# A change to a kernel

A Trainium2 kernel in raw Bass. Each change is traced through the code before it is run; then its result is given, and at the end why.

## The inputs

From the reference program:

~~~python
kernel_name = 'mk_adj_preln_d2_adj_r2_f3b90c'
~~~

The reference program's inputs, by name, type and shape:

~~~text
x: float32 [8192, 128]
adj: float32 [8192, 8192]
L0_gnn_weight: float32 [128, 128]
L0_gnn_att_weight: float32 [4, 64]
L1_gnn_W_msg: float32 [128, 128]
L1_gnn_b_msg: float32 [128]
L1_gnn_W_ih: float32 [384, 128]
L1_gnn_W_hh: float32 [384, 128]
L1_gnn_b_ih: float32 [384]
L1_gnn_b_hh: float32 [384]
~~~

## The kernel

This version passes the check below. Parts that the changes do not touch are left out, as marked.

~~~python
from contextlib import ExitStack
import numpy as np
import concourse.bass as bass
from concourse import mybir
F32 = mybir.dt.float32
BF16 = mybir.dt.bfloat16
I32 = mybir.dt.int32
ALU = mybir.AluOpType
ACT = mybir.ActivationFunctionType
AX = mybir.AxisListType
P = 128
N, D = 8192, 128
H = 4
F = D // H
T = N // P
G = 4
NG = T // G
# ... lines 18 to 20 left out
SLOTS = 4
# ... lines 22 to 25 left out
LAST = N - (BITS - 1) * WORDS
CUT = (0, BITS // 2 * WORDS, N)
PIECE = CUT[1]
SEG = [(0, HALF // 2), (HALF // 2, HALF)]
CAND = 4 * 8
LEVELS = 3
# ... lines 32 to 38 stand in the diff
TW = D + H
assert WORDS <= 1 << IBITS and BITS + IBITS <= 24 and WORDS == 2 * HALF and 0 < LAST <= WORDS
def gat_gru_kernel(nc, x, adj, weight, att, W_msg, b_msg, W_ih, W_hh, b_ih, b_hh, out):
    ctx = ExitStack()
    with ctx:
        def sb(name, shape, dt=F32):
            return ctx.enter_context(nc.sbuf_tensor(name, shape, dt))
        def sem(name):
            return ctx.enter_context(nc.semaphore(name))
        wh_table = nc.dram_tensor("wh_table", [N, TW], F32, kind="Internal").ap()
        g_table = nc.dram_tensor("g_table", [N, D], F32, kind="Internal").ap()
        adj_values = adj.rearrange("i (j o) -> (i j) o", o=1)
        x_rows = x.rearrange("(t p) d -> p t d", p=P)
# ... lines 52 to 54 left out
        x1 = sb("x1", [P, T, D])
        rs1 = sb("rs1", [P, T])
        nmr1 = sb("nmr1", [P, T])
        nbr_idx = sb("nbr_idx", [P, T, 3], I32)
# ... lines 59 to 74 left out
        a_blk = sb("a_blk", [P, 2 * H])
# ... lines 76 to 80 left out
        adj_in = sb("adj_in", [P, SLOTS, PIECE])
        ind = sb("ind", [P, 2, N], BF16)
# ... lines 83 to 91 left out
        nbr = sb("nbr", [P, G, K])
        first2 = sb("first2", [P, G, 2])
# ... lines 94 to 100 left out
        edge_j = sb("edge_j", [P, G])
        idx = sb("idx", [P, G, 3], I32)
# ... lines 103 to 107 left out
        checks = sb("checks", [P, 4, NG])
# ... lines 109 to 114 left out
        valid3 = sb("valid3", [P, 2, G, 3])
# ... lines 116 to 118 left out
        rows_in = sb("rows_in", [P, 2, G, 3, TW])
        vals_in = sb("vals_in", [P, 2, G, 3])
# ... lines 121 to 152 left out
        hsum = sb("hsum", [P, NG])
        hbar = sb("hbar", [P, 1])
        hbar_b = sb("hbar_b", [P, P])
        bias_in = sb("bias_in", [P, 7])
# ... lines 157 to 174 left out
        start = rows_in[0:96].rearrange("p a g k c -> p (a g k c)")
        b_raw = start[:, 0:6 * D]
        b_all = start[:, 6 * D:11 * D]
# ... lines 178 to 182 left out
        adj_row = adj_in[:, 0:2, :].rearrange("p s c -> p (s c)")[:, 0:N]
# ... lines 184 to 205 left out
        ps_recv = ps_small[:, 16:16 + G * K].rearrange("p (g k) -> p g k", g=G)
        ps_pm = ps_small[:, 96:96 + G * 2 * H].rearrange("p (g k) -> p g k", g=G)
        ps_c = ps_small[:, 160:160 + G * KR * (H + 1)].rearrange("p (g k c) -> p g k c", g=G, k=KR)
# ... lines 209 to 214 stand in the diff
        const_done = sem("const_done")
        var_done = sem("var_done")
        sd_done = sem("sd_done")
# ... lines 218 to 222 left out
        hT_done = sem("hT_done")
# ... lines 224 to 230 left out
        ind_done = sem("ind_done")
# ... lines 232 to 248 left out
        agg_mm = sem("agg_mm")
# ... lines 250 to 311 left out
        def tiles(t0, n=G):
            return bass.ds(t0, n)
# ... lines 314 to 326 stand in the diff
            body(2, 0, "ctb")
            body(3, 1, "ctbg")
            with eng.Fori(2, NG // 2) as i:
                body(i * 2, 0, "ctbg")
                body(i * 2 + 1, 1, "ctbg")
            body(NG, 0, "tbg")
            body(NG + 1, 1, "bg")
            body(NG + 2, 0, "g")
        with nc.Block() as block:
            @block.sync
            def _(sp):
# ... lines 338 to 354 stand in the diff
                        load(i * 2 + 2 + n // 2, n % 2, n)
            @block.gpsimd
# ... lines 357 to 366 stand in the diff
                    for t in range(G):
                        for k in range(3):
                            nc.gpsimd.indirect_dma_start(
                                out=rows_in[:, par, t, k, :], out_offset=None, in_=wh_table,
                                in_offset=bass.IndirectOffsetOnAxis(ap=idx[:, t, k:k + 1], axis=0),
                            ).then_inc(gathered[par], 16)
                            nc.gpsimd.indirect_dma_start(
                                out=vals_in[:, par, t, k:k + 1], out_offset=None, in_=adj_values,
                                in_offset=bass.IndirectOffsetOnAxis(ap=val_idx[:, t, k:k + 1], axis=0),
                            ).then_inc(gathered[par], 16)
                def store(q, par):
                    pool.wait_ge(table_rows, q + 1)
                    pool.dma_start(wh_rows[:, tiles(q * G), :], t_buf[:, par]).then_inc(table_out[par], 16)
                with pool.Fori(0, NG // 2) as i:
                    store(i * 2, 0)
                    store(i * 2 + 1, 1)
                for par in range(2):
                    pool.wait_ge(table_out[par], 16 * (NG // 2))
                gather(0, 0)
                gather(1, 1)
                with pool.Fori(1, NG // 2) as i:
                    for par in range(2):
                        pool.wait_ge(agg_mm, i * 2 + par - 1)
                        gather(par, i * 2 + par)
            @block.scalar
            def _(act):
                act.dma_start(wx[:, 0:D], weight).then_inc(w_in, 16)
# ... lines 394 to 404 stand in the diff
                        .then_inc(sd_done, 1)
                def turned0(q):
# ... lines 407 to 409 left out
                    nc.scalar.activation(hT[:, q % 2].rearrange("p g d -> p (g d)"), ps[:, turn_bank(q), :], ACT.Relu,
                                         accum_out=hsum[:, q:q + 1]).then_inc(hT_done, 1)
                def indicate(s, t, half):
                    tile = s * G + t
                    slot = (2 * t + half) % SLOTS
                    if not isinstance(tile, int) or tile >= 2:
                        act.wait_ge(pack_done, tile - 1)
                    act.wait_ge(adj_sem[slot], (s * 2 + (2 * t + half) // SLOTS + 1) * 16)
                    a, b = CUT[half], CUT[half + 1]
                    nc.scalar.activation(ind[:, t % 2, a:b], adj_in[:, slot, 0:b - a].bitcast(I32), ACT.Relu, bias=1.0, scale=-1.0,
                                         accum_out=empty[:, bass.ds(tile * 2 + half, 1)]).then_inc(ind_done, 1)
                def h2_rows(s):
                    act.wait_ge(ln2_done, s + 1)
                    for t in range(G):
                        ins = nc.scalar.activation(h2[:, t, :],
                                                   tile_of(x1, s * G + t),
                                                   ACT.Relu, bias=nmr1[:, tiles(s * G + t, 1)], scale=rs1[:, tiles(s * G + t, 1)])
# ... lines 427 to 430 left out
                def message_out(s, par):
                    act.wait_ge(g_mm, s + 1)
                    if not isinstance(s, int) or s >= 2:
# ... lines 434 to 436 left out
                    act.dma_start(g_rows[:, tiles(s * G), :], g_buf[:, par, :, 0:D]).then_inc(g_out[par], 16)
# ... lines 438 to 452 left out
                def body(s, par, do):
                    def scan(t, half):
# ... lines 455 to 464 stand in the diff
                        scan(1, 0)
                    if "g" in do:
                        deviation(s - 3)
                    if "c" in do:
                        scan(1, 1)
                    if "g" in do:
                        h2_rows(s - 3)
                    if "c" in do:
                        scan(2, 0)
                    if "g" in do:
                        h2_columns(s - 3)
                    if "t" in do:
                        received(s - 1)
                    if "c" in do:
                        scan(2, 1)
                    if "g" in do:
                        message_out(s - 3, 1 - par)
                    if "c" in do:
                        scan(3, 0)
                    if "b" in do:
                        spread(s - 2)
                    if "c" in do:
                        scan(3, 1)
                    if "b" in do:
                        exps(s - 2)
                schedule(act, body)
            @block.tensor
            def _(pe):
                pe.wait_ge(const_done, 2)
                pe.wait_ge(w_in, W_DMAS * 16)
                nc.tensor.transpose(ps[:, 5, 0:P], wx[:, 0:D], ident[:]).then_inc(wtr_done, 1)
# ... lines 496 to 508 stand in the diff
                def project(q):
                    pe.wait_ge(hT_done, q + 1)
# ... lines 511 to 516 left out
                def mean_row():
                    pe.wait_ge(hbar_done, 1)
                    pe.wait_ge(table_rows, NG)
                    nc.tensor.matmul(ps[:, 5, 0:D], hbar_b[:], wx[:, 0:D], start=True, stop=True).then_inc(whbar_mm, 1)
                def pack(s, t):
                    tile = s * G + t
                    for half in range(2):
                        pe.wait_ge(ind_done, tile * 2 + half + 1)
                        if half == 0 and (not isinstance(tile, int) or tile >= 2):
                            pe.wait_ge(seg_done, tile - 1)
                        for u in range(2):
# ... lines 528 to 530 left out
                            for b in range(half * (BITS // 2), (half + 1) * (BITS // 2)):
                                c0 = b * WORDS + u * HALF
                                w = min(HALF, N - c0)
# ... lines 534 to 537 left out
                        if isinstance(s, int) and s < 2:
                            m = tile * 2 + half
                            for q in units(m):
# ... lines 541 to 547 stand in the diff
                    if busy:
                        pe.wait_ge(recv_done, s + 2)
                    for t in range(G):
# ... lines 551 to 568 left out
                def aggregate(s, par):
                    pe.wait_ge(weighted, s + 1)
                    for t in range(G):
                        o = ps[:, 5 + t // 2, (t % 2) * TW:(t % 2 + 1) * TW]
                        nc.tensor.matmul(o, ident[:], rows_in[:, par, t, 0, :], start=True, stop=False)
                        nc.tensor.matmul(o, ident[:], rows_in[:, par, t, 1, :], start=False, stop=False)
                        ins = nc.tensor.matmul(o, ownT[:, par, t, :], rows_in[:, par, t, 2, :], start=False, stop=True)
                    ins.then_inc(agg_mm, 1)
                def message_columns(s):
                    pe.wait_ge(h2_done, s + 1)
                    if not isinstance(s, int) or s >= 1:
# ... lines 580 to 588 left out
                def body(s, par, do):
                    if "g" in do:
                        aggregate(s - 3, 1 - par)
                    if "c" in do:
                        pack(s, 0)
                    if "t" in do:
                        list_places(s - 1, "g" in do)
                    if "c" in do:
                        pack(s, 1)
                    if "g" in do:
                        message_columns(s - 3)
                    if "t" in do:
                        send_lists(s - 1, 1 - par)
                    if "g" in do:
                        message_rows(s - 3)
                    if "c" in do:
                        pack(s, 2)
                    if "b" in do:
                        rest_logits(s - 2, par, "t" in do)
                        maxima(s - 2, par)
                    if "c" in do:
                        pack(s, 3)
                schedule(pe, body)
# ... lines 612 to 614 left out
            def _(dve):
                V = nc.vector
                steps = [0]
                def link(ins):
                    steps[0] += 1
                    ins.then_inc(dve_step, 1)
                    dve.wait_ge(dve_step, steps[0])
# ... lines 622 to 624 left out
                link(V.memset(a_blk[:], 0.0))
                link(V.memset(b_raw[:], 0.0))
                V.memset(b_all[:], 0.0).then_inc(const_done, 1)
# ... lines 628 to 651 left out
                for b in range(BITS):
                    V.tensor_scalar(bit_w[:, b, :], ident[:], -float(1 << (b + IBITS)), None, ALU.mult)
                for t in range(G):
                    V.tensor_copy(send[:, t, K - 1:K], pid1[:])
                    V.tensor_scalar(tile_row[:, t:t + 1], pid[:], float(t * P), None, ALU.add)
                    ins = V.memset(tile_low[:, t:t + 1], float(t * P - 1))
                ins.then_inc(const_done, 1)
                def bias_rows():
                    dve.wait_ge(b_in, B_DMAS * 16)
                    V.tensor_tensor(bias[:], bias_in[:, 0:2], bias_in[:, 3:5], ALU.add)
                    V.tensor_tensor(b_all[:, 0:2 * D], b_raw[:, 0:2 * D], b_raw[:, 3 * D:5 * D], ALU.add)
                    V.tensor_copy(b_all[:, 2 * D:3 * D], b_raw[:, 2 * D:3 * D])
                    link(V.tensor_copy(b_all[:, 3 * D:4 * D], b_raw[:, 5 * D:6 * D]))
                    link(V.tensor_copy(b_hi[:], b_all[:]))
                    link(V.tensor_copy(b_rows[:], b_hi[:]))
                    link(V.tensor_tensor(b_part[:], b_all[:], b_hi[:], ALU.subtract))
                    link(V.tensor_copy(b_lo[:], b_part[:]))
                    link(V.tensor_copy(b_rows[32:64, :], b_lo[32:64, :]))
                    link(V.tensor_tensor(b_part[:], b_part[:], b_lo[:], ALU.subtract))
                    link(V.tensor_copy(b_rows[64:96, :], b_part[64:96, :]))
# ... lines 672 to 678 stand in the diff
                    st = st0[:, c * XC:(c + 1) * XC, :]
                    mean, half, var = columns_of(mean0, c), columns_of(half0, c), columns_of(var0, c)
                    V.tensor_tensor(half, st[:, :, 1], st[:, :, 4], ALU.subtract)
# ... lines 682 to 685 left out
                def norm0(c):
                    dve.wait_ge(sd_done, c + 1)
                    link(V.reciprocal(columns_of(rs0, c), columns_of(sd0, c)))
                    link(V.scalar_tensor_tensor(out=columns_of(nmr0, c), in0=columns_of(mean0, c), scalar=-0.5, in1=columns_of(rs0, c),
                                                op0=ALU.mult, op1=ALU.mult))
                def rows0(q):
                    if q >= 2:
                        dve.wait_ge(htr_done, q - 1)
                    for t in range(G):
                        n = q * G + t
                        ins = V.tensor_scalar(h_buf[q % 2][:, t, :], x1[:, n, :], rs0[:, n:n + 1], nmr0[:, n:n + 1], ALU.mult, ALU.add)
                    ins.then_inc(h_done, 1)
                def table(q):
                    dve.wait_ge(wh_done, q + 1)
                    if q >= 2:
                        dve.wait_ge(table_out[q % 2], (q // 2) * 16)
                    v = ps[:, 5:7, 0:2 * (TW + H)].rearrange("p b (t c) -> p b t c", t=2)
                    V.tensor_copy(parent[:, tiles(q * G), :].rearrange("p (b t) h -> p b t h", b=2), v[:, :, :, TW:TW + H])
                    V.tensor_copy(child[:, tiles(q * G), :].rearrange("p (b t) h -> p b t h", b=2), v[:, :, :, D:TW])
                    V.tensor_copy(t_buf[:, q % 2].rearrange("p (b t) c -> p b t c", b=2), v[:, :, :, 0:TW]) \
                        .then_inc(table_rows, 1)
                def mean_row():
                    dve.wait_ge(hT_done, NG)
                    link(V.tensor_reduce(hbar[:], hsum[:], AX.X, ALU.add))
                    V.tensor_scalar(hbar_b[:], hbar_b[:], hbar[:, 0:1], None, ALU.mult).then_inc(hbar_done, 1)
                link(V.memset(hbar_b[:], 1.0 / N))
                variance0(0)
                variance0(1)
                norm0(0)
# ... lines 715 to 720 left out
                V.tensor_copy(wx[:, D:D + 2 * H], ps[:, 4, 0:2 * H]).then_inc(wtr_out, 1)
                rows0(0)
                rows0(1)
# ... lines 724 to 740 stand in the diff
                def search(s, t):
                    dve.wait_ge(pack_done, s * G + t + 1)
                    dve.sem_inc(passed_dve, 1)
                    for j in range(4):
# ... lines 745 to 747 left out
                def decode(s):
# ... lines 749 to 753 left out
                    for n in range(LEVELS):
                        V.tensor_scalar(top[:].bitcast(I32), bits[:].bitcast(I32), 0x7F800000, None, ALU.bitwise_and)
                        link(V.tensor_scalar(expo[:], bits[:].bitcast(I32), 23, None, ALU.logical_shift_right))
                        V.scalar_tensor_tensor(out=taken[:, :, n * CAND:(n + 1) * CAND], in0=expo[:], scalar=float(WORDS),
                                               in1=word_i[:], op0=ALU.mult, op1=ALU.add)
                        link(V.tensor_tensor(bits[:], bits[:], top[:], ALU.subtract))
# ... lines 760 to 762 left out
                def list_neighbours(s, par):
                    for t in range(G):
                        ins = V.max(nbr[:, t, 0:8], taken[:, t, :])
                    link(ins)
                    for t in range(G):
                        ins = V.match_replace(out=taken2[:, t, :], in_to_replace=nbr[:, t, 0:8], in_values=taken[:, t, :], imm_value=0.0)
                    link(ins)
                    for t in range(G):
                        ins = V.max(nbr[:, t, 8:16], taken2[:, t, :])
                    link(ins)
                    V.tensor_scalar(valid[:, par], nbr[:], float(NEI0), None, ALU.is_ge)
                    V.tensor_scalar(send[:, :, 0:KR], nbr[:, :, 2:K], float(NEI0), 0.0, ALU.subtract, ALU.max)
                    link(V.tensor_scalar(first2[:], nbr[:, :, 0:2], float(NEI0), 0.0, ALU.subtract, ALU.max))
                    V.tensor_reduce(checks[:, 2, bass.ds(s, 1)], nbr[:, :, K - 1], AX.X, ALU.max)
                    V.tensor_reduce(rest[:], valid[:, par, :, 2:K], AX.X, ALU.add).then_inc(rest_done, 1)
                def list_edges(s, par):
                    dve.wait_ge(off_done, s + 1)
                    link(V.tensor_copy(send[:, :, KR], ps_off))
                    link(V.tensor_tensor(list_end[:], rest[:], send[:, :, KR], ALU.add))
# ... lines 782 to 785 left out
                    for t in range(G):
                        ins = V.scalar_tensor_tensor(out=own[:, par, t, :], in0=iota[:], scalar=list_end[:, t:t + 1],
                                                     in1=below[:, t, :], op0=ALU.is_lt, op1=ALU.subtract)
                    ins.then_inc(own_done, 1)
                def edge_indices(s, par):
                    dve.wait_ge(recv_done, s + 1)
                    V.tensor_scalar(valid3[:, par, :, 2], recv[:, :, K - 1], 0.0, None, ALU.is_gt)
                    V.tensor_copy(valid3[:, par, :, 0:2], valid[:, par, :, 0:2])
                    link(V.tensor_scalar(place[:], recv[:, :, KR], -1.0, pid[:, 0:1], ALU.mult, ALU.add))
                    link(V.tensor_tensor(sel[:, par], iota[:, 0:KR].unsqueeze(1).to_broadcast([P, G, KR]),
                                         place[:].unsqueeze(2).to_broadcast([P, G, KR]), ALU.is_equal))
                    link(V.tensor_tensor(picked[:], sel[:, par], recv[:, :, 0:KR], ALU.mult))
                    V.tensor_copy(idx[:, :, 0:2], first2[:])
                    V.tensor_copy(row_f[:, :, 0], tile_row[:])
                    V.tensor_copy(row_f[:, :, 1], tile_row[:])
                    link(V.tensor_reduce(edge_j[:], picked[:], AX.X, ALU.add))
                    V.tensor_copy(idx[:, :, 2], edge_j[:])
                    V.tensor_copy(edge_row[:, tiles(s * G)], recv[:, :, K - 1])
                    link(V.tensor_tensor(row_f[:, :, 2], recv[:, :, K - 1], tile_low[:], ALU.add))
                    link(V.tensor_scalar(row_f[:, :, 2], row_f[:, :, 2], 0.0, None, ALU.max))
                    V.tensor_copy(nbr_idx[:, tiles(s * G), :], idx[:])
                    V.tensor_scalar(tile_row[:], tile_row[:], float(G * P), None, ALU.add)
                    V.tensor_scalar(tile_low[:], tile_low[:], float(G * P), None, ALU.add)
                    link(V.tensor_copy(row_i[:], row_f[:]))
                    link(V.tensor_scalar(row_i[:], row_i[:], int(np.log2(N)), None, ALU.logical_shift_left))
                    V.tensor_tensor(val_idx[:], row_i[:], idx[:], ALU.bitwise_or).then_inc(idx_done, 1)
                    for t in range(G):
                        ins = V.tensor_scalar(ownT[:, par, t, :], iota1[:], recv[:, t, K - 1:K], None, ALU.is_equal)
                    link(ins)
                def child_logits(s, par):
                    dve.wait_ge(gathered[par], (s - par) * (3 * G * 2 * 8) + 3 * G * 2 * 16)
                    link(V.tensor_tensor(nbr_val[:, tiles(s * G), :], vals_in[:, par], valid3[:, par], ALU.mult))
                    link(V.tensor_scalar(mask[:], nbr_val[:, tiles(s * G), :], 0.0, None, ALU.is_gt))
                    V.tensor_tensor(cm[:, :, :, 0:H], rows_in[:, par, :, :, D:TW],
# ... lines 820 to 824 left out
                def row_maximum(s, par):
# ... lines 826 to 832 left out
                    V.tensor_copy(pm[:, :, 0:H], parent[:, tiles(s * G), :])
# ... lines 834 to 837 left out
                def edge_logits(s, par):
                    dve.wait_ge(pm3_done, s + 1)
                    lgv = lg[:].rearrange("p (g k) h -> p g k h", g=G)
                    link(V.tensor_tensor(lgv, rows_in[:, par, :, :, D:TW], pm3[:, :, :, 0:H], ALU.add))
                    link(V.scalar_tensor_tensor(out=lg2[:], in0=lg[:], scalar=ALPHA, in1=lg[:], op0=ALU.mult, op1=ALU.max))
                    link(V.tensor_tensor(lgv, lg2[:].rearrange("p (g k) h -> p g k h", g=G), pm3[:, :, :, H:2 * H], ALU.subtract))
                    V.tensor_scalar(lg[:], lg[:], 0.0, None, ALU.min).then_inc(lg_done, 1)
                def weigh(s, par):
                    dve.wait_ge(ex_done, s + 1)
                    r = rows_in[:, par].rearrange("p g k c -> p (g k) c")
# ... lines 848 to 850 left out
                    V.tensor_tensor(rf, rf, r[:, :, D:TW].unsqueeze(3).to_broadcast([P, 3 * G, H, F]), ALU.mult) \
                        .then_inc(weighted, 1)
                def add_first(s):
                    dve.wait_ge(agg_mm, s + 1)
# ... lines 855 to 858 left out
                    for b in range(2):
                        V.tensor_tensor(attn[:, 2 * b:2 * b + 2, :].rearrange("p t (h f) -> p t h f", h=H),
                                        agg[:, b, :, 0:D].rearrange("p t (h f) -> p t h f", h=H),
                                        rz[:, 2 * b:2 * b + 2, :].unsqueeze(3).to_broadcast([P, 2, H, F]), ALU.mult)
                    for t in range(G):
                        ins = V.scalar_tensor_tensor(out=xb[:, t, :], in0=whbar[:], scalar=none[:, t:t + 1], in1=tile_of(x1, s * G + t),
# ... lines 865 to 867 left out
                    V.tensor_copy(x1[:, tiles(s * G), :], attn[:])
# ... lines 869 to 874 left out
                def finish_norm(s):
                    dve.wait_ge(sd2_done, s + 1)
                    link(V.reciprocal(rs1[:, tiles(s * G)], sd[:]))
                    V.scalar_tensor_tensor(out=nmr1[:, tiles(s * G)], in0=mv[:, :, 0], scalar=-1.0, in1=rs1[:, tiles(s * G)], op0=ALU.mult, op1=ALU.mult) \
                        .then_inc(ln2_done, 1)
                def body(s, par, do):
                    early = isinstance(s, int) and s < 2
                    if "g" in do:
                        weigh(s - 3, 1 - par)
                    if "t" in do:
                        search(s - 1, 3)
                        decode(s - 1)
                    if "g" in do:
                        add_first(s - 3)
                    if early:
                        woven(s * 2 * G)
                        woven(s * 2 * G + 1)
                    if "c" in do:
                        search(s, 0)
                    if "t" in do:
                        list_neighbours(s - 1, 1 - par)
                    if "g" in do:
                        finish_norm(s - 3)
                    if early:
                        woven(s * 2 * G + 2)
                        woven(s * 2 * G + 3)
                    if "t" in do:
                        list_edges(s - 1, 1 - par)
                    if "c" in do:
                        search(s, 1)
                    if "b" in do:
                        child_logits(s - 2, par)
                    if early:
                        woven(s * 2 * G + 4)
                        woven(s * 2 * G + 5)
                    if "t" in do:
                        edge_indices(s - 1, 1 - par)
                    if "b" in do:
                        row_maximum(s - 2, par)
                    if "c" in do:
                        search(s, 2)
                    if early:
                        woven(s * 2 * G + 6)
                        woven(s * 2 * G + 7)
                    if "b" in do:
                        edge_logits(s - 2, par)
                    if steps[0]:
                        restart()
                schedule(dve, body)
                V.tensor_reduce(over[:, 4:5], empty[:], AX.X, ALU.max)
                link(V.tensor_reduce(over[:, 0:4], checks[:], AX.X, ALU.max))
                for n, bound in enumerate((0.5, float(1 << IBITS), float(NEI0), P + 0.5, PIECE + 0.5)):
# ... lines 927 to 933 left out
        with nc.Block() as block:
            @block.sync
            def _(sp):
                general = sp.value_load(over_i[0:1, 0:1], min_val=0, max_val=1)
                with sp.If(general > 0):
                    sp.dma_start(all_rows, wh_rows[:, :, 0:D]).then_inc(gen_all, 16)
                    with sp.Fori(0, T) as i:
                        sp.wait_ge(gen_tile, i + 1)
                        sp.dma_start(adj_row, adj[bass.ds(i * P, P), :]).then_inc(gen_in, 16)
                        sp.dma_start(gen_x, x[bass.ds(i * P, P), :]).then_inc(gen_in, 16)
                    sp.wait_ge(gen_tile, T + 1)
                    sp.dma_start(all_rows, g_rows).then_inc(gen_all, 16)
                    with sp.Fori(0, T) as i:
                        sp.wait_ge(gen_tile, i + (T + 1))
                        sp.dma_start(adj_row, adj[bass.ds(i * P, P), :]).then_inc(gen_in, 16)
                        sp.wait_ge(gen_final, i + 1)
                        sp.dma_start(out[bass.ds(i * P, P), :], gen_out).then_inc(gen_stored, 16)
                    sp.wait_ge(gen_stored, 16 * T)
                with sp.Else():
                    with sp.Fori(0, NG // 2) as i:
                        for par in range(2):
                            sp.wait_ge(fin_done, i * 2 + par + 1)
                            sp.dma_start(out_rows[:, tiles((i * 2 + par) * G), :], fin[:, par]).then_inc(out_done[par], 16)
                    for par in range(2):
                        sp.wait_ge(out_done[par], 16 * (NG // 2))
            @block.gpsimd
            def _(pool):
# ... lines 961 to 963 left out
                with pool.Else():
                    def gather(q):
                        if q >= RING:
                            pool.wait_ge(agg2_mm, q - RING + 1)
                        for t in range(G):
                            for k in range(3):
                                nc.gpsimd.indirect_dma_start(
                                    out=edges_in[:, q % RING, t, k, :], out_offset=None, in_=g_table,
                                    in_offset=bass.IndirectOffsetOnAxis(ap=nbr_idx[:, q * G + t, k:k + 1], axis=0),
                                ).then_inc(edges_landed[q % RING], 16)
                    for par in range(2):
                        pool.wait_ge(g_out[par], 16 * (NG // 2))
                    pool.sem_inc(passed_pool, 1)
                    for q in range(NG):
                        gather(q)
            @block.vector
            def _(dve):
                V = nc.vector
                steps = [0]
                def link(ins):
                    steps[0] += 1
                    ins.then_inc(dve_step, 1)
                    dve.wait_ge(dve_step, steps[0])
# ... lines 987 to 994 left out
                with dve.If(general > 0):
                    dve.sem_inc(gen_tile, 1)
                    dve.sem_inc(gen_store_free, 1)
                    with dve.Fori(0, T) as i:
# ... lines 999 to 1003 left out
                        with dve.Fori(0, T) as b:
# ... lines 1005 to 1026 left out
                        with dve.Fori(0, T) as b:
# ... lines 1028 to 1034 left out
                            link(V.tensor_tensor(gen_lg, gen_lg, gen_pm[:, H:2 * H, :], ALU.subtract))
# ... lines 1036 to 1045 left out
                        link(V.tensor_tensor(attn[:, 0, :].rearrange("p (h f) -> p h f", h=H), gen_acc[:, 0:D].rearrange("p (h f) -> p h f", h=H),
                                             rz[:, 0, :].unsqueeze(2).to_broadcast([P, H, F]), ALU.mult))
                        link(V.scalar_tensor_tensor(out=xb[:, 0, :], in0=whbar[:], scalar=none[:, 0:1], in1=gen_x, op0=ALU.mult, op1=ALU.add))
                        link(V.tensor_tensor(attn[:, 0, :], attn[:, 0, :], xb[:, 0, :], ALU.add))
                        V.tensor_copy(tile_of(x1, i), attn[:, 0, :])
# ... lines 1051 to 1053 left out
                        link(V.reciprocal(rs1[:, tiles(i, 1)], sd[:, 0:1]))
                        V.scalar_tensor_tensor(out=nmr1[:, tiles(i, 1)], in0=mv[:, 0, 0:1], scalar=-1.0, in1=rs1[:, tiles(i, 1)],
                                               op0=ALU.mult, op1=ALU.mult).then_inc(gen_ln, 1)
                        restart()
                    with dve.Fori(0, T) as i:
# ... lines 1059 to 1062 left out
                        with dve.Fori(0, T) as b:
# ... lines 1064 to 1076 left out
                        link(V.tensor_tensor(gen_u, gen_h, gen_n, ALU.subtract))
                        V.tensor_tensor(gen_pen, gen_n, tile_of(x1, i), ALU.add)
# ... lines 1079 to 1086 left out
                with dve.Else():
                    def prepare(q, k):
                        par = k % 2
                        if not isinstance(q, int) or q >= 2:
                            dve.wait_ge(agg2_mm, q - 1)
                        for t in range(G):
                            V.tensor_scalar(ownT[:, par, t, :], iota1[:], edge_row[:, tiles(q * G + t, 1)], None, ALU.is_equal)
                        dve.wait_ge(edges_landed[k], (q - k) * (3 * G * 16 // RING) + 3 * G * 16)
                        r = edges_in[:, k].rearrange("p g k c -> p (g k) c")
                        V.tensor_tensor(r, r, nbr_val[:, tiles(q * G), :].rearrange("p g k -> p (g k)").unsqueeze(2)
                                        .to_broadcast([P, 3 * G, D]), ALU.mult).then_inc(weighted2, 1)
                    def candidate(q):
                        dve.wait_ge(rz_done, q * 2 + 1)
                        dve.wait_ge(gate_mm, q * 3 + 3)
                        V.scalar_tensor_tensor(out=uT, in0=ps[:, 3, :], scalar=bias_in[:, 5:6], in1=rT, op0=ALU.add, op1=ALU.mult) \
# ... lines 1102 to 1104 left out
                    def add_rows(q, k):
                        par = k % 2
                        dve.wait_ge(rows_mm, q + 1)
                        if not isinstance(q, int) or q >= 2:
# ... lines 1109 to 1111 left out
                    def mix(q, k):
                        dve.wait_ge(n_done, q + 1)
                        V.tensor_tensor(dT, h2T[:, k, :], nT, ALU.subtract).then_inc(diff_done, 1)
# ... lines 1115 to 1119 left out
                    def body(q, k, before=True, after=True):
                        if after:
                            prepare(q + 2, (k + 2) % RING)
                        candidate(q)
                        if before:
                            add_rows(q - 1, (k - 1) % RING)
                        mix(q, k)
# ... lines 1127 to 1138 left out
            def _(act):
# ... lines 1140 to 1171 left out
                with act.Else():
# ... lines 1173 to 1184 left out
                    def messages(q, k):
                        act.wait_ge(agg2_mm, q + 1)
                        nc.scalar.activation(msgT[:, k % 2, :], ps[:, 6 + k % 2, :], ACT.Relu, bias=bias_in[:, 6:7]).then_inc(msg_done, 1)
                    def body(q, k, begun=True, ahead=2):
                        if ahead > 0:
                            columns(q + 1, (k + 1) % RING)
                            messages(q + 1, (k + 1) % RING)
                        act.wait_ge(gate_mm, q * 3 + 1)
                        if begun:
                            act.wait_ge(pre_done, q)
                        nc.scalar.activation(rT, ps[:, 0, :], ACT.Sigmoid, bias=bias[:, 0:1]).then_inc(rz_done, 1)
                        act.wait_ge(gate_mm, q * 3 + 2)
                        nc.scalar.activation(zT[:, k % 2, :], ps[:, 1, :], ACT.Sigmoid, bias=bias[:, 1:2]).then_inc(rz_done, 1)
                        if ahead > 1:
                            normed(q + 2, (k + 2) % RING)
                        act.wait_ge(pre_done, q + 1)
                        nc.scalar.activation(nT, uT, ACT.Tanh, bias=bias_in[:, 2:3]).then_inc(n_done, 1)
# ... lines 1202 to 1214 left out
            def _(pe):
# ... lines 1216 to 1266 left out
                with pe.Else():
# ... lines 1268 to 1306 left out
                    def body(q, k, before=True, after=True):
                        if after:
                            turn2(q + 1, (k + 1) % RING)
                            aggregate2(q + 1, (k + 1) % RING)
                        gates(q, k)
                        if before:
                            rows_back(q - 1, (k - 1) % RING)
# ... lines 1314 to 1343 left out
~~~

## The check

Each version is built for the chip and then run in the instruction-level simulator with its race detector on. The run must end, and the outputs must be finite and agree with the reference within bounds. A version can fail by a data race, a semaphore race, a deadlock, NaN or inf, wrong values, a read of memory that it has not written, or a refusal by the build. The simulator fills memory that was never written with NaN and refuses most reads of bytes that still belong to an earlier tile. The race detector takes semaphore waits and drains, with what follows from them, as order. Queue order serves between TensorE's matmuls and transposes, except in the row-tile case below; on another engine it does not order a compute instruction's write after an earlier compute instruction's read, whatever the distance. It also counts as data races, when nothing orders them, two engines on one PSUM bank and 32-partition quadrant, reads included; two matmuls from different row tiles of one tiling mode into one bank and quadrant; and two Pool instructions in which different Q7 cores both read or both write the same 16 partitions, the cores being counted from each operand's start partition. A wait on an engine's compute instruction covers its earlier compute instructions. Most reads of SBUF or PSUM bytes last written under another tensor's name are refused, padding included.

## Change 1, to the kernel above

~~~diff
--- before.py
+++ after.py
@@ -32,7 +32,8 @@
 K = 16
 KR = K - 2
 NEI0 = (127 + IBITS) * WORDS
-W_DMAS = 4 + 2 * H
+W_DMAS = 4
+A_DMAS = 2 * H
 B_DMAS = 9 + 7
 XC = 16
 RING = 4
@@ -209,6 +210,7 @@
         ps_tr = ps[:, 7, :].rearrange("p (g d) -> p g d", g=G)
         x_in = [sem(f"x_in{i}") for i in range(T // XC)]
         b_in = sem("b_in")
+        att_in = sem("att_in")
         w_in = sem("w_in")
         adj_sem = [sem(f"adj_in{i}") for i in range(SLOTS)]
         iota_done = sem("iota_done")
@@ -314,13 +316,10 @@
         def tile_of(a, t):
             return a[:, bass.ds(t, 1), :].rearrange("p o d -> p (o d)")
         def units(m):
-            if 2 <= m < 2 * G:
-                return (2 * m - 4, 2 * m - 3)
-            if 2 * G <= m < 3 * G:
-                return (m + G,)
-            return ()
+            a = m - 1 + (m > 4) + (m > 8)
+            return (a, a + 1) if m in (4, 8) else (a,) if 1 <= m <= 14 else ()
         def turn_bank(q):
-            return 4 if q % 2 and q < 3 * G else 7
+            return 4 if q in (4, 9) else 7
         def schedule(eng, body):
             body(0, 0, "c")
             body(1, 1, "ct")
@@ -338,17 +337,10 @@
                 def load(tile, half, slot):
                     a, b = CUT[half], CUT[half + 1]
                     sp.dma_start(adj_in[:, slot, 0:b - a], adj[bass.ds(tile * P, P), a:b]).then_inc(adj_sem[slot], 16)
+                for c in range(0, T // XC, 2):
+                    sp.dma_start(x1[:, c * XC:(c + 1) * XC, :], x_rows[:, c * XC:(c + 1) * XC, :]).then_inc(x_in[c], 16)
                 for n in range(SLOTS):
                     load(n // 2, n % 2, n)
-                sp.wait_ge(const_done, 1)
-                for r in (0, 32, 64):
-                    sp.dma_start(b_raw[r:r + 1, 0:3 * D], b_ih.rearrange("(o d) -> o d", o=1)).then_inc(b_in, 16)
-                    sp.dma_start(b_raw[r:r + 1, 3 * D:6 * D], b_hh.rearrange("(o d) -> o d", o=1)).then_inc(b_in, 16)
-                    sp.dma_start(b_all[r:r + 1, 4 * D:5 * D], b_msg.rearrange("(o d) -> o d", o=1)).then_inc(b_in, 16)
-                for c in range(3):
-                    sp.dma_start(bias_in[:, c:c + 1], b_ih[c * P:(c + 1) * P].rearrange("(p o) -> p o", o=1)).then_inc(b_in, 16)
-                    sp.dma_start(bias_in[:, 3 + c:4 + c], b_hh[c * P:(c + 1) * P].rearrange("(p o) -> p o", o=1)).then_inc(b_in, 16)
-                sp.dma_start(bias_in[:, 6:7], b_msg.rearrange("(p o) -> p o", o=1)).then_inc(b_in, 16)
                 with sp.Fori(0, T // 2 - 1) as i:
                     for n in range(SLOTS):
                         sp.wait_ge(ind_done, i * SLOTS + n + 1)
@@ -357,10 +349,19 @@
             def _(pool):
                 nc.gpsimd.iota(iota_i[:], [[1, WORDS]], base=0, channel_multiplier=0)
                 nc.gpsimd.iota(pid_i[:], [[0, 1]], base=0, channel_multiplier=1).then_inc(iota_done, 1)
-                for c in range(T // XC):
-                    for n in range(2):
-                        tt = c * XC + n * (XC // 2)
-                        pool.dma_start(x1[:, tt:tt + XC // 2, :], x_rows[:, tt:tt + XC // 2, :]).then_inc(x_in[c], 16)
+                pool.wait_ge(const_done, 1)
+                for h in range(H):
+                    rows = slice(h * F, (h + 1) * F)
+                    pool.dma_start(a_blk[rows, h:h + 1], att[h, F:2 * F].rearrange("(f o) -> f o", o=1)).then_inc(att_in, 16)
+                    pool.dma_start(a_blk[rows, H + h:H + h + 1], att[h, 0:F].rearrange("(f o) -> f o", o=1)).then_inc(att_in, 16)
+                for r in (0, 32, 64):
+                    pool.dma_start(b_raw[r:r + 1, 0:3 * D], b_ih.rearrange("(o d) -> o d", o=1)).then_inc(b_in, 16)
+                    pool.dma_start(b_raw[r:r + 1, 3 * D:6 * D], b_hh.rearrange("(o d) -> o d", o=1)).then_inc(b_in, 16)
+                    pool.dma_start(b_all[r:r + 1, 4 * D:5 * D], b_msg.rearrange("(o d) -> o d", o=1)).then_inc(b_in, 16)
+                for c in range(3):
+                    pool.dma_start(bias_in[:, c:c + 1], b_ih[c * P:(c + 1) * P].rearrange("(p o) -> p o", o=1)).then_inc(b_in, 16)
+                    pool.dma_start(bias_in[:, 3 + c:4 + c], b_hh[c * P:(c + 1) * P].rearrange("(p o) -> p o", o=1)).then_inc(b_in, 16)
+                pool.dma_start(bias_in[:, 6:7], b_msg.rearrange("(p o) -> p o", o=1)).then_inc(b_in, 16)
                 def gather(par, s):
                     pool.wait_ge(idx_done, s + 1)
                     pool.sem_inc(passed_pool, 1)
@@ -394,11 +395,8 @@
                 act.dma_start(w_raw[:, 0, :], W_msg).then_inc(w_in, 16)
                 act.dma_start(w_raw[:, 1:4, :], W_ih.rearrange("(c p) d -> p c d", p=P)).then_inc(w_in, 16)
                 act.dma_start(w_raw[:, 4:7, :], W_hh.rearrange("(c p) d -> p c d", p=P)).then_inc(w_in, 16)
-                act.wait_ge(const_done, 1)
-                for h in range(H):
-                    rows = slice(h * F, (h + 1) * F)
-                    act.dma_start(a_blk[rows, h:h + 1], att[h, F:2 * F].rearrange("(f o) -> f o", o=1)).then_inc(w_in, 16)
-                    act.dma_start(a_blk[rows, H + h:H + h + 1], att[h, 0:F].rearrange("(f o) -> f o", o=1)).then_inc(w_in, 16)
+                for c in range(1, T // XC, 2):
+                    act.dma_start(x1[:, c * XC:(c + 1) * XC, :], x_rows[:, c * XC:(c + 1) * XC, :]).then_inc(x_in[c], 16)
                 def deviation0(c):
                     act.wait_ge(var_done, c + 1)
                     nc.scalar.activation(sd0[:, c * XC:(c + 1) * XC], var0[:, c * XC:(c + 1) * XC], ACT.Sqrt, bias=epsc[:, 0:1]) \
@@ -455,10 +453,13 @@
                         indicate(s, t, half)
                         if isinstance(s, int) and s < 2:
                             m = s * 2 * G + 2 * t + half
-                            if m < T // XC:
-                                deviation0(m)
+                            if 2 + m < T // XC:
+                                deviation0(2 + m)
                             for q in units(m):
                                 turned0(q)
+                    if isinstance(s, int) and s == 0:
+                        deviation0(0)
+                        deviation0(1)
                     if "c" in do:
                         scan(0, 0)
                         scan(0, 1)
@@ -496,13 +497,14 @@
                 for c in range(7):
                     ins = nc.tensor.transpose(ps[:, 6 + c // 4, (c % 4) * P:(c % 4 + 1) * P], w_raw[:, c, :], ident[:])
                 ins.then_inc(wtr_done, 1)
+                pe.wait_ge(att_in, A_DMAS * 16)
                 pe.wait_ge(wtr_out, 1)
                 nc.tensor.matmul(ps[:, 4, 0:2 * H], wxT[:], a_blk[:], start=True, stop=True).then_inc(wtr_done, 1)
                 pe.wait_ge(wtr_out, 4)
                 def turn0(q):
                     pe.wait_ge(h_done, q + 1)
                     if q >= 1:
-                        pe.wait_ge(hT_done, q if turn_bank(q - 1) == turn_bank(q) else q - 1)
+                        pe.wait_ge(hT_done, q if turn_bank(q - 1) == turn_bank(q) == 7 else q - 1)
                     for t in range(G):
                         ins = nc.tensor.transpose(ps[:, turn_bank(q), t * P:(t + 1) * P], h_buf[q % 2][:, t, :], ident[:])
                     ins.then_inc(htr_done, 1)
@@ -541,7 +543,7 @@
                                 project(q)
                             for q in units(m + 1):
                                 turn0(q)
-                            if m == 3 * G:
+                            if m == 15:
                                 mean_row()
                 def rest_logits(s, par, busy):
                     pe.wait_ge(crest_done, s + 1)
@@ -672,7 +674,7 @@
                 def columns_of(a, c):
                     return a[:, c * XC:(c + 1) * XC]
                 def variance0(c):
-                    dve.wait_ge(x_in[c], 32)
+                    dve.wait_ge(x_in[c], 16)
                     for t in range(c * XC, (c + 1) * XC):
                         ins = V.bn_stats(st0[:, t, :], x1[:, t, :])
                     link(ins)
@@ -724,17 +726,17 @@
                 variance0(2)
                 norm0(1)
                 variance0(3)
-                norm0(2)
-                norm0(3)
                 def woven(m):
-                    for q in units(m):
-                        table(q)
+                    if m in (2, 4):
+                        norm0(m // 2 + 1)
                     for q in units(m + 1):
                         if q >= 2:
                             rows0(q)
-                    if m == 3 * G - 1:
+                    for q in units(m):
+                        table(q)
+                    if m == 14:
                         mean_row()
-                    if m == 3 * G + 1:
+                    if m == 15:
                         bias_rows()
                         dve.wait_ge(whbar_mm, 1)
                         link(V.tensor_copy(whbar[:], ps[:, 5, 0:D]))
~~~

### Trace

1. Hunks in order.
 - W_DMAS drops to 4 and A_DMAS = 8 is new.
 - Semaphore `att_in` is added.
 - `units` and `turn_bank` (PSUM banks 4 and 7) are rewritten.
 - SP: x1 chunks 0 and 2 are loaded first; the bias loads and the `const_done` wait go.
 - Pool: the x1 loads go; it takes the `const_done` wait, the a_blk loads (`att_in`) and the bias loads into b_raw, b_all and bias_in (`b_in`).
 - ACT: loses the `const_done` wait and the a_blk loads; gains x1 chunks 1 and 3.
 - ACT `body`: deviation0(0) and (1) come before the scans; 2 and 3 are woven in.
 - PE: a wait on `att_in`, a changed `hT_done` wait in turn0, and mean_row at m == 15.
 - DVE: `x_in` wait of 16. In woven: norm0(2) and (3) at m = 2 and 4, rows0 before table, mean_row at 14, bias_rows at 15.

2. Load counts. ACT issues weight, W_msg, W_ih and W_hh, so `w_in` reaches 64 = W_DMAS * 16. Pool issues 2 × 4 loads on `att_in`, reaching 128 = A_DMAS * 16. On `b_in`, three rows × 3 is 9, and 3 × 2 + 1 is 7, which makes B_DMAS = 16. Each x1 chunk is one DMA, so `dve.wait_ge(x_in[c], 16)` is its full count. The Trainium skill's DMA page says only the full increment of 16 means that all data landed, and each chunk has its own semaphore. Counts close.

3. Does a_blk or b_raw get loaded before its memset? Pool has `pool.wait_ge(const_done, 1)`, and the first increment is on `V.memset(b_all[:], 0.0).then_inc(const_done, 1)`, after the linked memsets of a_blk and b_raw. Pool increments `iota_done` before that wait, so the wait cannot starve a DVE wait on the iotas. Plain DMAs with no cast are legal on Pool. Closed.

4. Does ACT lose an order with its `const_done` wait? Its first compute is now deviation0(0), behind `act.wait_ge(var_done, c + 1)`. variance0 follows the `const_done` section on DVE, so that wait covers the DVE constants before it. The memset of epsc is in left-out lines; if it is an early DVE instruction it is covered.

5. `units` by hand, with NG = 16. m = 1, 2, 3 give 0, 1, 2. m = 4 gives (3, 4). m = 5, 6, 7 give 5, 6, 7. m = 8: a = 7 + 1 = 8, giving (8, 9). m = 9: a = 8 + 2 = 10. m = 14 gives 15. m = 0 and 15 give nothing. Every q from 0 to 15 appears once, in order.

6. Banks. Only q = 4 and 9 use bank 4. turn0(4) waits `hT_done` 3 and writes bank 4 while bank 7 still holds q = 3. turn0(5) takes the else branch and waits 4, so turned0(3) has left bank 7. turn0(8) waits 8. turn0(9) waits 8 and bank 4 is free, since q = 4 was read long before. turn0(10) waits 9. turn0(9) runs at PE m = 7, and project(9) at m = 8 waits for ACT's read, ahead of `list_places(0)`. No bank conflict appears.

7. Can the new woven order deadlock? First trips: woven(1) runs table(0), fed by project(0) at PE m = 1. woven(2): norm0(2) waits `sd_done` 3, from deviation0(2) at ACT m = 0, whose variance is already issued; rows0(2) waits `htr_done` 1. woven(3): rows0(4) waits `htr_done` 3, from turn0(2) at PE m = 2. Tile 2 on PE waits `seg_done` 1, and search(0, 0) precedes woven(2).
 Middle: woven(8) runs rows0(10), waiting `htr_done` 9 from turn0(8) at PE m = 7, then tables 8 and 9.
 Last: woven(12) needs project(13) at PE m = 12, after `send_lists(0, ...)`; list_edges(0) stands earlier on DVE. woven(14) runs table(15), fed by PE m = 14, whose tile 7 waits `seg_done` 6, after search(1, 1). woven(15) waits `whbar_mm`, and PE mean_row at m = 15 needs `hbar_done` (woven(14)) and `table_rows` 16. The body of project's waits is partly left out, but the printed waits show no cycle.

8. Rows and constants: rows0(4) to (7) use norm0(1), done before woven. rows0(8) and (9) at woven(7) use norm0(2), and rows0(12) at woven(10) uses norm0(3), done at woven(4). `h_buf[q % 2]` is guarded by `htr_done` q - 1. Closed.

9. The moved bias_rows. Its inputs are views: `start = rows_in[0:96]...`, `b_raw = start[:, 0:6 * D]`, `b_all = start[:, 6 * D:11 * D]`. One parity of rows_in holds G * 3 * TW = 12 * 132 = 1584 floats per partition, so columns 0 to 1407 lie wholly in parity 0. Who overwrites them, and behind what? Pool's gather(0, 0) writes `out=rows_in[:, par, t, k, :]` with par = 0.

10. Conditions of gather(0, 0): `pool.wait_ge(table_out[par], 16 * (NG // 2))` for both parities, that is 128 each, and `pool.wait_ge(idx_done, s + 1)`, that is 1. The last table store waits `table_rows` 16, raised by table(15) in woven(14). `idx_done` 1 comes from edge_indices(0, 0).

11. Where do these fall on DVE in body(1, 1, "ct")? The printed order is woven(12), woven(13), edge_indices(0, 0), search(1, 2), woven(14), woven(15). In the passing code bias_rows ran at m == 3 * G + 1 = 13, directly before edge_indices, so the later `idx_done` increment covered its reads and writes. Now it runs at m == 15, after both edge_indices(0, 0) and table(15).

12. Does anything else order it? gather has only the `idx_done` wait; its `pool.sem_inc(passed_pool, 1)` is an increment. store waits only `table_rows`. The `b_in` wait on DVE orders the loads before bias_rows, not the gathers after it. `whbar_mm` is waited on after bias_rows and is not seen by Pool. mean_row sits between table(15) and bias_rows but does not hold Pool. So `V.tensor_tensor(b_all[:, 0:2 * D], b_raw[:, 0:2 * D], ...)` and the following copies access bytes of rows_in on partitions 0 to 95 that the gathers may write at the same time. The missing order holds on every schedule, whatever the actual timing.

13. Remaining place: mean_row at PE m = 15 writes `ps[:, 5, 0:D]`, after `pe.wait_ge(table_rows, NG)` has freed bank 5. DVE reads it behind `whbar_mm`, and aggregate reaches bank 5 only in body 3, behind `weighted`. No fault there.

14. Weighing: loads, banks, counts and the wait chain hold as printed. The certain fault is that bias_rows has moved past `idx_done` and the last `table_rows` increment, the only guards on reusing the parity 0 area of rows_in. The race detector should report DVE's bias_rows against the first gather DMAs. Wrong biases would be a later effect, only if a gather actually landed early. The forecast is a data race in SBUF.

Verdict before the run: it fails with a data race (chance of passing: 4 in 100).

### Result

The version failed with a data race.

~~~text
RaceCondition: Single-core race (core 0)
WRITE(rows_in) without proper synchronization with prior op READ(rows_in) which is DVE instruction #362, but this WRITE is only synchronized with DVE instructions through #358. The current op is SDMA packets on SWDGE queue 0 (qPoolDynamic) engines 0,1,2,3,4,5,6,7,8,9,10,11,12,13,14,15 (#40 on engine 0).
Prior Instruction I-2935 : DVE TensorTensor out=[dt.float32@rows_in_set+768:[[3168, 96], [1, 256]]] in=[dt.float32@rows_in_set:[[3168, 96], [1, 256]], dt.float32@rows_in_set+384:[[3168, 96], [1, 256]]] op=AluOpType.add 
Current Instruction I-173 :  PL DMACopy out=[dt.float32@rows_in_set:[[3168, 128], [1, 132]]] in=[dt.float32@wh_table_set:[[132, 8192], [1, 132]], dt.int32@idx_set:[[12, 128], [1, 1]], R[Pool_last_index_171]] queue=qPoolDynamic mode=Copy oob_is_err=True cce_op=AluOpType.bypass single_packet=False ant_dge_precooked=False  update:S[gathered0]+=16
~~~

## Trying a fix

Steps 9 to 12 found it. The message's READ, DVE #362, is bias_rows' first b_raw addition; its WRITE, I-173, is a gather into parity 0 of rows_in, ordered only through #358. The conversion must precede `idx_done` 1; m == 13 is the latest such slot, leaving whbar at 15.

~~~diff
--- before.py
+++ after.py
@@ -737,6 +737,7 @@
                     if m == 14:
                         mean_row()
+                    if m == 13:
+                        bias_rows()
                     if m == 15:
-                        bias_rows()
                         dve.wait_ge(whbar_mm, 1)
                         link(V.tensor_copy(whbar[:], ps[:, 5, 0:D]))
~~~

At m == 13 every access of bias_rows stands before edge_indices(0, 0), so the increment that gather(0, 0) awaits covers it. The bias loads need only `const_done` and come before Pool's stores, so the `b_in` wait cannot close a cycle. whbar stays behind mean_row, its copy still linked. The last bias copy is linked too. The remaining risk is a fault behind this race in the moved loads or the left-out parts of project. Chance of passing: 89 in 100.

The patched version passed the check.

The pass confirms that calling `bias_rows()` at m == 13, before `edge_indices(0, 0)`, removes the reported race, and that no second fault stops this run; the patched version was not run on a chip. It cures the fault by restoring the old place. The try was too strict in saying that the conversion must precede `idx_done` 1: before its first gather Pool also waits for `table_rows` 16, so by the printed waits a place in woven(14) before `table(15)` would be ordered too; that place was not run. Only the shift of the bias arithmetic to m == 15 is given up; the Pool loads, new chunks and mean row stay. The pass covers these hunks together, none alone.

## Why change 1 failed

The deciding rule is the check's: waits make order, and a wait covers only DVE instructions up to the increment it awaits. In the kernel before the change, `idx_done` protected the bias reads, because `bias_rows()` stood before `edge_indices(0, 0)`. On a chip likewise only semaphores order Pool's DMA against DVE, so a gather landing early would corrupt biases or rows; whether it does is not run.

The trace in hindsight. The forecast of the trace was right, and steps 9 to 12 decided it. Recounts agree: 1584 floats per parity, views ending at 1407, A_DMAS 8, B_DMAS 16. Step 4 rested on the left-out memset of epsc, and steps 6 and 7 partly on left-out waits in project and `send_lists`. The first result settled only the race. The patched version's pass adds that its run ends without a deadlock or a reported bank conflict, which agrees with steps 6 and 7.

To carry over. When work on a buffer view is moved later, find every other name for those bytes and check that at least one increment which the other engine awaits before it reuses them still comes after the moved work.
